# A change to a kernel

A Trainium2 kernel in raw Bass. Each change is traced through the code before it is run; then its result is given, and at the end why.

## The inputs

From the reference program:

~~~python
kernel_name = 'mk_seq_postln_d1_jaxref_r4_20d2d7'
~~~

The reference program's inputs, by name, type and shape:

~~~text
L0_attn_x: float32 [16, 512, 512]
L0_attn_W_to_kv: float32 [128, 512]
L0_attn_W_compress: float32 [64, 128]
L0_attn_ln_gamma: float32 [64]
L0_attn_ln_beta: float32 [64]
L0_attn_W_q_comp: float32 [64, 64]
L0_attn_W_kv_comp: float32 [128, 64]
L0_attn_W_comp2lat: float32 [128, 64]
L0_attn_W_out_res: float32 [512, 128]
L0_attn_b_out_res: float32 [512]
L0_ffn_gate_w: float32 [64, 512]
L0_ffn_w_gate: float32 [64, 512, 256]
L0_ffn_w_up: float32 [64, 512, 256]
L0_ffn_w_down: float32 [64, 256, 512]
~~~

## The kernel

This version passes the check below. Parts that the changes do not touch are left out, as marked.

~~~python
from contextlib import ExitStack
import concourse.bass as bass
from concourse import mybir
F32 = mybir.dt.float32
BF16 = mybir.dt.bfloat16
F16 = mybir.dt.float16
I32 = mybir.dt.int32
U32 = mybir.dt.uint32
ALU = mybir.AluOpType
ACT = mybir.ActivationFunctionType
AX = mybir.AxisListType
P = 128
SEQS, SEQ, D = 16, 512, 512
TOKENS = SEQS * SEQ
LAT, DC = 128, 64
E, TOPK, CAP, FF = 64, 8, 256, 256
KD = D // P
KF = FF // P
JT = SEQ // P
PAIRS = SEQS // 2
TILES = 2 * JT
HALVES = CAP // P
BLOCKS = E * HALVES
ROW = D + E
DUMMY = CAP
EPS = 1e-5
# ... lines 27 to 36 stand in the diff
    total = nc.dram_tensor("running_sum", [TOKENS + DUMMY, D], F32, kind="Internal").ap()
    ctx = ExitStack()
    sems = {}
    places = []
    def sb(name, shape, dt=F32):
        return ctx.enter_context(nc.sbuf_tensor(name, shape, dt))
    def S(name):
        return sems[name]
    def wait(eng, name, per, q, k):
        value = q * per + k
        if isinstance(value, int) and value <= 0:
            return
        eng.wait_ge(S(name), value)
    def wait_apart(eng, *waits):
        for name, per, q, k in waits:
            wait(eng, name, per, q, k)
        if not all(isinstance(q, int) for _, _, q, _ in waits):
# ... lines 54 to 60 left out
    def tile_at(p, m, lag):
        d = m - lag
        return p + d // TILES, d % TILES
    def live(q):
        return not isinstance(q, int) or 0 <= q < PAIRS
    with ctx:
        rope_sb = sb("rope_sb", [P, 4, SEQ])
        ident = sb("ident", [P, P])
# ... lines 69 to 74 left out
        local_id = sb("local_id", [P, TILES])
# ... lines 76 to 79 left out
        scrap_v = sb("scrap_v", [P, 64])
        scrap_p = sb("scrap_p", [P, 64])
# ... lines 82 to 94 stand in the diff
        w_in_mean = sb("w_in_mean", [P, KD])
        bias_cols = sb("bias_cols", [P, KD])
        bias_rep = sb("bias_rep", [P, KD, P])
        bias_gate = sb("bias_gate", [P, E])
        minus_one = sb("minus_one", [P, 1])
        xT_sb = sb("xT_sb", [P, KD, TILES * P])
        x_sb = sb("x_sb", [P, TILES, D])
        x1_sb = sb("x1_sb", [P, TILES, D])
        c_sq = sb("c_sq", [P, TILES, DC])
        c_ssq = sb("c_ssq", [P, TILES])
        c_var = sb("c_var", [P, TILES])
        c_rstd = sb("c_rstd", [P, TILES])
        c_norm = sb("c_norm", [P, TILES, DC])
        chT = sb("chT", [P, SEQ])
        turned = sb("turned", [P, 4, SEQ])
        qT = sb("qT", [P, SEQ])
        kT = sb("kT", [P, SEQ])
        v_sb = sb("v_sb", [P, JT, P])
        neg_max = sb("neg_max", [P, TILES])
        exp_sum = sb("exp_sum", [P, TILES])
# ... lines 115 to 122 stand in the diff
        y_var = sb("y_var", [P, 2])
        y_negmean = sb("y_negmean", [P, 2])
        y_rstd = sb("y_rstd", [P, TILES])
        y_shift = sb("y_shift", [P, TILES])
        x_gate_in = sb("x_gate_in", [P, TILES, E])
        x_gate = sb("x_gate", [P, TILES, E])
        o_gate = sb("o_gate", [P, TILES, E])
# ... lines 130 to 140 left out
        earlier = sb("earlier", [P, E], BF16)
# ... lines 142 to 152 left out
        hot_block = sb("hot_block", [P, 2, TOPK, P, 2], F16)
# ... lines 154 to 176 left out
        bank = [ctx.enter_context(nc.psum_tensor(f"bank{i}", [P, 512], F32)) for i in range(8)]
        FINAL = 4
        ROUNDS3 = TOKENS // (FINAL * P)
        for name in (
            "bias_gate_ps", "bias_loaded", "c_norm_done", "c_rstd_done", "c_sq_done", "c_ssq_done",
            "c_var_done", "chT_done", "chT_ps", "choice_sum", "chosen_done", "compressed", "const_done",
            "const_loaded", "dummy_stored", "earlier_done", "exp_done", "f_mv_done", "f_rstd_done",
            "f_stats_done", "f_var_done", "final_done", "folded", "gate_centred", "gate_done",
# ... lines 185 to 198 stand in the diff
        ):
            sems[name] = ctx.enter_context(nc.semaphore(name))
        for m in range(TILES):
            for name in ("x_loaded%d" % m, "x1_stored%d" % m):
                sems[name] = ctx.enter_context(nc.semaphore(name))
# ... lines 204 to 209 stand in the diff
            with eng.Fori(3, PAIRS - 1) as p:
                body(p)
# ... lines 212 to 221 left out
        def _(sp):
# ... lines 223 to 225 left out
            def load_xT(q):
                sp.dma_start(xT_sb[:, :, :].rearrange("p k n -> p (k n)"),
                             xT_t[bass.ds(q, 1), :, :].rearrange("a p n -> p (a n)")
                             ).then_inc(S("xT_loaded"), 16)
# ... lines 230 to 238 left out
            sp.dma_start(gate_sb[:, :, :], gateT.rearrange("(k p) e -> p k e", p=P)).then_inc(S("gate_loaded"), 16)
# ... lines 240 to 242 left out
            sp.dma_start(ident[:, :], const[0, :, :]).then_inc(S("const_loaded"), 16)
# ... lines 244 to 246 left out
            for b in range(2):
                part = slice(DC * b, DC * b + DC)
                sp.dma_start(proj[part, :, part], w_proj.rearrange("c p n -> p c n")).then_inc(S("const_loaded"), 16)
                sp.dma_start(gamma_sb[part, :], gamma).then_inc(S("const_loaded"), 16)
                sp.dma_start(beta_sb[part, :], beta).then_inc(S("const_loaded"), 16)
            sp.dma_start(bias_sb[:, :], bias[0:1, :].to_broadcast([P, D])).then_inc(S("bias_loaded"), 16)
# ... lines 253 to 257 left out
            sp.dma_start(local_id[:, :], const[10, :, 0:TILES]).then_inc(S("route_loaded"), 16)
            sp.wait_ge(S("zeros_ready"), 1)
            for h in range(DUMMY // P):
                rows = slice(TOKENS + h * P, TOKENS + (h + 1) * P)
                sp.dma_start(table[rows, 0:D], zeros[:, :]).then_inc(S("dummy_stored"), 16)
                sp.dma_start(table[rows, D:ROW], zeros[:, 0:E]).then_inc(S("dummy_stored"), 16)
# ... lines 264 to 272 stand in the diff
                        wait(sp, "x1_done", TILES, q, t + 1)
                        sp.dma_start(row_t[bass.ds(q, 1), slot_of(t), :, 0:D].rearrange("a p d -> p (a d)"),
                                     x1_sb[:, t, :]).then_inc(S("x1_stored%d" % t), 16)
                        sp.dma_start(sum_t[bass.ds(q, 1), slot_of(t), :, :].rearrange("a p d -> p (a d)"),
                                     x1_sb[:, t, :]).then_inc(S("x1_stored%d" % t), 16)
                    q, t = tile_at(p, m, LAG_OUT + 1)
                    if live(q) and (not isinstance(q, int) or q + 1 < PAIRS):
                        wait(sp, "res_done", TILES, q, t + 1)
# ... lines 281 to 328 left out
        def _(pe):
# ... lines 330 to 353 left out
            for k in range(KD):
                last = nc.tensor.matmul(bank[5][:, 0:E], bias_rep[:, k, :], gate_sb[:, k, :],
                                        start=(k == 0), stop=(k == KD - 1))
# ... lines 357 to 359 left out
            pe.wait_ge(S("folded"), 1)
# ... lines 361 to 366 stand in the diff
                            wait(pe, "qk_ready", 2, p, 2)
                        wait(pe, "exp_done", TILES, p, m - 1)
                        s_ps = bank[2 + m % 2]
                        n = P * (j + 1)
                        part = slice(DC * b, DC * b + DC)
                        nc.tensor.matmul(s_ps[:, 0:n], qT[part, P * j:P * (j + 1)], kT[part, 0:n],
                                         start=True, stop=False)
                        nc.tensor.matmul(s_ps[:, P * j:n], ident_h[:, :], causal_h[:, :],
# ... lines 375 to 410 stand in the diff
                        wait(pe, "earlier_done", 1, q3, 1)
                        wait(pe, "ids_done", 1, q3, 0)
                        pos = bank[7][:, :].rearrange("p (t e) -> p t e", e=E)
                        nc.tensor.matmul(pos, before_h[:, :], chosen[:, :, :], start=True, stop=False)
                        for s in range(TILES - 1):
                            n = TILES - 1 - s
                            nc.tensor.matmul(pos[:, s + 1:TILES, :], ones_h[:, :],
                                             chosen[:, s:s + 1, :].to_broadcast([P, n, E]),
                                             start=False, stop=False)
                        nc.tensor.matmul(pos, ones_h[:, :], earlier[:, None, :].to_broadcast([P, TILES, E]),
                                         start=False, stop=True).then_inc(S("pos_ps"), 1)
                    if 3 <= m <= 6 and live(q3):
                        c = m - 3
                        wait(pe, "hot_done", 4, q3, c + 1)
                        for i in range(2 * TOPK):
                            last = nc.tensor.matmul(bank[7][:, 0:BLOCKS], hot_place[:, c % 2, i // 2, :, i % 2],
                                                    hot_block[:, c % 2, i // 2, :, i % 2],
                                                    start=(c == 0 and i == 0), stop=(c == 3 and i == 2 * TOPK - 1))
# ... lines 429 to 459 stand in the diff
                            wait(pe, "chT_done", 1, q1, 1)
                            nc.tensor.matmul(bank[1][:, :], proj[:, 0, :], chT[:, :], start=True, stop=True
                                             ).then_inc(S("proj_ps"), 1)
                            nc.tensor.matmul(bank[0][:, :], proj[:, 1, :], chT[:, :], start=True, stop=True
                                             ).then_inc(S("proj_ps"), 1)
                        if m == 6:
                            wait(pe, "turned_done", 4, q1, 1)
                            nc.tensor.matmul(bank[1][:, :], proj[:, 2, :], chT[:, :], start=True, stop=True
                                             ).then_inc(S("proj_ps"), 1)
                            wait(pe, "turned_done", 4, q1, 2)
                            nc.tensor.matmul(bank[0][:, :], proj[:, 3, :], chT[:, :], start=True, stop=True
# ... lines 471 to 478 stand in the diff
                    if live(q):
# ... lines 480 to 495 stand in the diff
                wait(pe, "gathered%d" % r, 32, g, 32)
                for i in range(2):
                    wait(pe, "xgT_done%d" % i, 2, g, r)
                    for kk in range(2):
                        for h in range(HALVES):
                            k = 2 * i + kk
                            at = CAP * kk + P * h
# ... lines 503 to 505 left out
            def up(g, r):
                wait(pe, "gu_loaded%d" % r, 16, g, 16)
                wait(pe, "xgT_done0", 2, g, r + 1)
                wait(pe, "xgT_done1", 2, g, r + 1)
                wait(pe, "h_done", 2, g, r)
                for u in range(2):
                    for f in range(KF):
                        for k in range(KD):
                            at = 2 * FF * k + FF * u + P * f
# ... lines 515 to 541 left out
        def _(dve):
# ... lines 543 to 559 left out
            nc.vector.tensor_add(w_in[:, :, :], w_in[:, :, :], w_in_ps).then_inc(S("w_in_done"), 1)
# ... lines 561 to 563 left out
            nc.vector.tensor_copy(w_out[:, :], bank[1][:, :]).then_inc(S("w_out_done"), 1)
# ... lines 565 to 580 left out
            nc.vector.tensor_copy(ramp_h[:, :, :], const_f[:, 4, :, None].to_broadcast([P, P, 2])
                                  ).then_inc(S("const_done"), 1)
            def body(p):
                for m in range(TILES):
                    if live(p):
                        wait(dve, "scores_done", TILES, p, m + 1)
# ... lines 587 to 629 stand in the diff
                                wait(dve, "qk_ready", 2, q1, 0)
                                nc.vector.tensor_mul(turned[:, i, :], bank[1 - i % 2][:, :], rope_sb[:, i, :]
                                                     ).then_inc(S("turned_done"), 1)
                    q3 = p - 2
                    if live(q3):
                        if m == 0:
                            wait(dve, "pos_ps", 1, q3, 1)
                            wait(dve, "slot_done", 1, q3, 0)
# ... lines 638 to 644 left out
                            wait(dve, "choice_sum", 1, q3, 1)
                            nc.vector.tensor_add(earlier[:, :], earlier[:, :], c_choice[:, :]).then_inc(S("earlier_done"), 1)
                        if m == 1:
                            wait_apart(dve, ("slot_done", 1, q3, 1))
# ... lines 649 to 651 left out
                            wait(dve, "slot8_done", 1, q3, 1)
                            nc.vector.tensor_scalar(slot_i[:, :, :], slot8[:, :, :], -1.0, None, ALU.add
                                                    ).then_inc(S("slot_i_done"), 1)
                            wait(dve, "slot_i_done", 1, q3, 1)
# ... lines 656 to 658 left out
                            wait(dve, "split_done", 1, q3, 1)
                            nc.vector.tensor_copy(block_h[:, :, :], block_i[:, :, :])
                            nc.vector.tensor_copy(place_h[:, :, :], place_i[:, :, :]).then_inc(S("split_f_done"), 1)
                        if 2 <= m <= 5:
                            c = m - 2
                            if c == 0:
                                wait(dve, "split_f_done", 1, q3, 1)
                            if c >= 2:
                                wait(dve, "hot_used", 4, q3, c - 1)
                            ramp = ramp_h[:, None, :, :].to_broadcast([P, TOPK, P, 2])
                            for hot, number in ((hot_place, place_h), (hot_block, block_h)):
                                by_two = number[:, 2 * c:2 * c + 2, :].rearrange("p s (h w) -> p (s h) w", w=2)
                                last = nc.vector.tensor_tensor(hot[:, c % 2, :, :, :], ramp,
# ... lines 672 to 683 stand in the diff
                                                           pair_base[:, 0:1].to_broadcast([P, BLOCKS]),
                                                           ALU.is_gt, ALU.mult)
                            nc.vector.tensor_add(ids_t[:, :], ids[:, :], bank[7][:, 0:BLOCKS]).then_inc(S("id_part_done"), 1)
# ... lines 687 to 695 stand in the diff
                            wait(dve, "l_exp_done", 1, q3, 0)
                            nc.vector.tensor_sub(l_cen[:, :, :], logits[:, :, :],
                                                 l_max[:, :, None].to_broadcast([P, TILES, E])).then_inc(S("l_cen_done"), 1)
                            wait(dve, "l_cen_done", 1, q3, 1)
                            nc.vector.tensor_scalar_max(l_cen[:, :, :], l_cen[:, :, :], LOG_TINY).then_inc(S("l_ready"), 1)
                        if m == 6:
                            wait(dve, "l_exp_done", 1, q3, 1)
                            nc.vector.reduce_sum(l_sum[:, :], l_exp[:, :, :], AX.X).then_inc(S("l_sum_done"), 1)
                            wait(dve, "l_sum_done", 1, q3, 1)
                            wait(dve, "probs_done", 1, q3, 0)
# ... lines 706 to 709 left out
                        if m == 7:
                            if isinstance(q3, int) and q3 == 0:
                                dve.wait_ge(S("dummy_stored"), 16 * 3 * (DUMMY // P))
                            wait_apart(dve, ("top8_done", 1, q3, 1))
# ... lines 714 to 716 left out
                            wait(dve, "l_left_done", 1, q3, 1)
                            wait(dve, "pos_ps", 1, q3, 0)
                            nc.vector.tensor_scalar(chosen[:, :, :], l_left[:, :, :], 0.5 * TAKEN, None, ALU.is_lt
                                                    ).then_inc(S("chosen_done"), 1)
                            wait(dve, "chosen_done", 1, q3, 1)
# ... lines 722 to 730 left out
            nc.vector.tensor_scalar(rows_u[:, :], ids_t[:, :], -1.0, None, ALU.add).then_inc(S("rows_step"), 1)
# ... lines 732 to 738 left out
            def evac(g, r):
                wait(dve, "xgT_ps", 4, g, 2 * r + 2)
                wait(dve, "up_ps", 4, g, 2 * r - 2)
                nc.vector.tensor_copy(xgT[:, r, 2:4, :].rearrange("p k c -> p (k c)"), bank[1][:, :]
                                      ).then_inc(S("xgT_done1"), 1)
# ... lines 744 to 760 left out
            def scale(g, r):
# ... lines 762 to 791 left out
            def final(g):
                for r in range(2):
# ... lines 794 to 804 left out
                    for s in range(FINAL):
                        last = nc.vector.tensor_scalar(x1_sb[:, FINAL * r + s, :], buf[:, s, :], f_mv[:, s, 0:1],
                                                f_rstd[:, s:s + 1], ALU.subtract, ALU.mult)
# ... lines 808 to 811 left out
        @block.scalar
# ... lines 813 to 818 stand in the diff
                        wait(act, "inv_done", TILES, p, m - 7)
                        n = P * (m // 2 + 1)
                        nc.scalar.activation(probs[:, m % 2, 0:n], bank[2 + m % 2][:, 0:n], ACT.Exp,
                                             bias=neg_max[:, m:m + 1], accum_out=exp_sum[:, m:m + 1]
                                             ).then_inc(S("exp_done"), 1)
# ... lines 824 to 863 stand in the diff
                        wait(act, "x1_stored%d" % t, 32, q, 0)
# ... lines 865 to 871 stand in the diff
            act.wait_ge(S("const_loaded"), 16 * 9)
            rounds(act, body)
            def evac(g, r):
                wait(act, "xgT_ps", 4, g, 2 * r + 1)
                wait(act, "up_ps", 4, g, 2 * r - 2)
                nc.scalar.copy(xgT[:, r, 0:2, :].rearrange("p k c -> p (k c)"), bank[0][:, :]
                               ).then_inc(S("xgT_done0"), 1)
# ... lines 879 to 882 left out
            def scale(g, r):
# ... lines 884 to 886 left out
                nc.scalar.activation(ye[:, HALVES * r, :], bank[4][:, :], ACT.Copy,
                                     scale=w_slot[:, HALVES * r:HALVES * r + 1]).then_inc(S("y_read0"), 1)
# ... lines 889 to 902 left out
        def _(pool):
# ... lines 904 to 907 left out
            def body(p):
                for m in range(TILES):
                    if live(p):
                        wait(pool, "x_loaded%d" % m, 16, p, 16)
                        nc.gpsimd.tensor_tensor(x_sb[:, m, :], x_sb[:, m, :], bias_sb[:, :], ALU.add
                                                ).then_inc(S("xb_done"), 1)
                    if m == 0 and live(p - 2):
                        wait(pool, "slot_sum", 1, p - 2, 1)
# ... lines 916 to 929 stand in the diff
                                                    ).then_inc(S("x_gate_done"), 1)
                        if live(p - 1):
                            wait(pool, "l_raw_done", 1, p - 1, 1)
                            wait(pool, "l_cen_done", 1, p - 1, 0)
# ... lines 934 to 939 stand in the diff
                        wait(pool, "mv_done", TILES, q, t + 1)
                        wait(pool, "shift_done", TILES, q, t - 1)
                        nc.gpsimd.tensor_tensor(y_var[:, t % 2:t % 2 + 1], y_mv[:, t, 1:2], eps_add[:, 0:1], ALU.add)
                        nc.gpsimd.tensor_tensor(y_negmean[:, t % 2:t % 2 + 1], y_mv[:, t, 0:1], minus_one[:, :], ALU.mult
# ... lines 944 to 950 left out
                        nc.gpsimd.tensor_tensor(y_shift[:, at:at + 1], y_negmean[:, t % 2:t % 2 + 1],
                                                y_rstd[:, at:at + 1], ALU.mult).then_inc(S("shift_done"), 1)
                    if m == 3 and live(p + 1):
                        wait(pool, "c_var_done", 1, p + 1, 1)
                        wait(pool, "c_norm_done", 1, p + 1, 0)
                        nc.gpsimd.tensor_tensor(c_rstd[:, :], c_var[:, :], eps_pow[:, :], ALU.pow
                                                ).then_inc(S("c_rstd_done"), 1)
                    if m == 6 and live(p - 1):
                        wait(pool, "l_inv_done", 1, p - 1, 1)
                        wait(pool, "probs_stored", 16, p - 1, 0)
# ... lines 961 to 973 stand in the diff
                    wait(pool, "scrap_written", 4, g - 3, 1)
# ... lines 975 to 981 left out
            def scatter(g, r):
                wait_apart(pool, ("added%d" % (1 - r), 32, g, 32 * r), ("y_read0", 2, g, r + 1),
                           ("y_read1", 2, g, r + 1))
                for h in range(HALVES):
                    nc.gpsimd.indirect_dma_start(
# ... lines 987 to 989 left out
                        bounds_check=TOKENS + DUMMY - 1, compute_op=ALU.add).then_inc(S("added%d" % r), 16)
# ... lines 991 to 1007 left out
            with pool.Fori(0, ROUNDS3 // 2) as g:
                for r in range(2):
                    wait(pool, "f_mv_done", 2, g, r + 1)
                    nc.gpsimd.tensor_tensor(f_var[:, :], f_mv[:, :, 1], eps_add[:, 0:FINAL], ALU.add).then_inc(S("f_var_done"), 1)
# ... lines 1012 to 1014 left out
def constants():
# ... lines 1016 to 1021 left out
    scale = f(DC ** -0.5)
# ... lines 1023 to 1070 left out
~~~

## The check

Each version is built for the chip and then run in the instruction-level simulator with its race detector on. The run must end, and the outputs must be finite and agree with the reference within bounds. A version can fail by a data race, a semaphore race, a deadlock, NaN or inf, wrong values, a read of memory that it has not written, or a refusal by the build. The simulator fills memory that was never written with NaN and refuses most reads of bytes that still belong to an earlier tile.

## Change 1, to the kernel above

~~~diff
--- before.py
+++ after.py
@@ -27,10 +27,8 @@
 LOG_TINY = -104.0
 TAKEN = -1e30
 LAG_PROBS = 1
-LAG_NORM = 2
-LAG_OT = 3
-LAG_OUT = 4
-LAG_X1 = 6
+LAG_OUT = 2
+LAG_X1 = 4
 def attention_router_moe(nc, xT, x, w_kv, w_compT, gamma, beta, w_proj, w_c2l, w_resT, bias, bias_col, gateT,
                          w_experts, rope, const, out):
     table = nc.dram_tensor("token_table", [TOKENS + DUMMY, ROW], F32, kind="Internal").ap()
@@ -82,13 +80,13 @@
         bias_sb = sb("bias_sb", [P, D])
         gamma_sb = sb("gamma_sb", [P, 1])
         beta_sb = sb("beta_sb", [P, 1])
-        gate_sb = sb("gate_sb", [P, KD, E])
         proj = sb("proj", [P, 5, P])
         w_kv_sb = sb("w_kv_sb", [LAT, D])
         w_comp_sb = sb("w_comp_sb", [LAT, DC])
         w_c2l_sb = sb("w_c2l_sb", [LAT, 2 * DC])
         w_sum = sb("w_sum", [LAT, D])
-        w_in = sb("w_in", [P, KD, DC])
+        w_x = sb("w_x", [P, KD, DC + E])
+        w_in, gate_sb = w_x[:, :, 0:DC], w_x[:, :, DC:DC + E]
         w_out = sb("w_out", [P, D])
         w_outT = sb("w_outT", [P, KD, P])
         w_out_gate = sb("w_out_gate", [P, E])
@@ -115,8 +113,7 @@
         exp_inv = sb("exp_inv", [P, TILES])
         probs = sb("probs", [P, 2, SEQ])
         probsT = sb("probsT", [P, 2, SEQ])
-        o_sb = sb("o_sb", [P, 2, P])
-        oT = sb("oT", [P, 2, P])
+        oT = sb("oT", [P, P])
         y_sb = sb("y_sb", [P, 4, D])
         y_stats = sb("y_stats", [P, 2, 6])
         y_mv = sb("y_mv", [P, TILES, 2])
@@ -185,14 +182,14 @@
             "gate_loaded", "gate_sum_ps", "h_done", "hot_done", "hot_ones", "hot_used", "id_part_done",
             "ids_done", "inv_done", "l_cen_done", "l_exp_done", "l_inv_done", "l_left_done", "l_max_done",
             "l_raw_done", "l_ready", "l_sum_done", "logits_done", "logits_ps", "logits_scaled", "max_done",
-            "mv_done", "oT_done", "oT_ps", "o_done", "o_ps", "out_ps", "pos_ps", "probsT_done", "probsT_ps",
+            "mv_done", "oT_done", "o_ps", "out_ps", "pos_ps", "probsT_done", "probsT_ps",
             "probs_done", "probs_stored", "proj_ps", "proj_zero", "qk_ready", "res_done", "route_loaded",
             "rows_ready", "rows_step", "rstd_done", "scores_done", "scrap_written", "shift_done",
             "slot8_done", "slot_done", "slot_i_done", "slot_sum", "split_done", "split_f_done", "started",
             "stats_done", "top8_done", "turned_done", "up_ps", "v_done", "v_ps", "w_fold2_loaded",
             "w_fold_loaded", "w_in_done", "w_in_ps", "w_in_shift", "w_in_sum", "w_new_done", "w_outT_done",
             "w_outT_ps", "w_out_done", "w_out_gate_ps", "w_out_ps", "w_slot_done", "w_sum_done", "x1_done",
-            "xT_loaded", "x_gate_done", "x_gate_ps", "x_gate_read", "xb_done", "xgT_done0", "xgT_done1",
+            "xT_loaded", "x_gate_done", "x_gate_read", "xb_done", "xgT_done0", "xgT_done1",
             "xgT_ps", "y_done", "y_read0", "y_read1", "y_var_done", "zeros_ready", "gu_loaded0",
             "gu_loaded1", "dn_loaded0", "dn_loaded1", "sum_loaded0", "sum_loaded1", "out_stored0",
             "out_stored1", "gathered0", "gathered1", "added0", "added1",
@@ -204,6 +201,12 @@
         block = ctx.enter_context(nc.Block())
         def slot_of(m):
             return (m % 2) * JT + m // 2
+        def wide(b):
+            return bank[b][:, :].rearrange("p (j w) -> p j w", w=DC + E)
+        def of_seq(tensor, b):
+            if len(tensor.shape) == 2:
+                return tensor[:, :].rearrange("p (j two) -> p j two", two=2)[:, :, b]
+            return tensor[:, :, :].rearrange("p (j two) c -> p j two c", two=2)[:, :, b, :]
         def rounds(eng, body):
             for p in (-1, 0, 1, 2):
                 body(p)
@@ -264,9 +267,9 @@
                 sp.dma_start(total[rows, :], zeros[:, :]).then_inc(S("dummy_stored"), 16)
             def body(p):
                 for m in range(TILES):
-                    if m == 4 and live(p + 2) and (not isinstance(p, int) or p + 2 >= 1):
+                    if m == 3 and live(p + 2) and (not isinstance(p, int) or p + 2 >= 1):
                         if not isinstance(p, int) or p + 2 < PAIRS:
-                            wait(sp, "x_gate_ps", 1, p + 1, 1)
+                            wait(sp, "compressed", 2, p + 1, 2)
                             load_xT(p + 2)
                     q, t = tile_at(p, m, LAG_X1)
                     if live(q):
@@ -361,6 +364,14 @@
             pe.wait_ge(S("const_done"), 5)
             def body(p):
                 for m in range(TILES):
+                    q, t = tile_at(p, m, LAG_PROBS)
+                    if live(q):
+                        wait(pe, "exp_done", TILES, q, t + 1)
+                        wait(pe, "probsT_done", TILES, q, t)
+                        for i in range(t // 2 + 1):
+                            last = nc.tensor.transpose(bank[4][:, P * i:P * (i + 1)],
+                                                       probs[:, t % 2, P * i:P * (i + 1)], ident[:, :])
+                        last.then_inc(S("probsT_ps"), 1)
                     j, b = m // 2, m % 2
                     if live(p):
                         if m == 0:
@@ -375,36 +386,14 @@
                                          start=False, stop=True).then_inc(S("scores_done"), 1)
                     q, t = tile_at(p, m, LAG_OUT)
                     if live(q):
-                        wait(pe, "oT_done", JT, q, t // 2 + 1)
+                        part = slice(DC * (t % 2), DC * (t % 2) + DC)
+                        wait(pe, "oT_done", TILES, q, t + 1)
                         wait(pe, "res_done", TILES, q, t)
-                        part = slice(DC * (t % 2), DC * (t % 2) + DC)
-                        nc.tensor.matmul(bank[6][:, :], oT[part, (t // 2) % 2, :], w_out[part, :],
+                        nc.tensor.matmul(bank[6][:, :], oT[part, :], w_out[part, :],
                                          start=True, stop=True).then_inc(S("out_ps"), 1)
-                    if live(q):
-                        q2, t2 = tile_at(p, m, LAG_NORM)
-                        if live(q2):
-                            wait(pe, "o_done", TILES, q2, t2 + 1)
                         wait(pe, "logits_done", TILES, q, t)
-                        part = slice(DC * (t % 2), DC * (t % 2) + DC)
-                        nc.tensor.matmul(bank[5][:, 384:384 + E], oT[part, (t // 2) % 2, :], w_out_gate[part, :],
+                        nc.tensor.matmul(bank[5][:, 2 * P:2 * P + E], oT[part, :], w_out_gate[part, :],
                                          start=True, stop=True).then_inc(S("logits_ps"), 1)
-                    q, t = tile_at(p, m, LAG_PROBS)
-                    if live(q):
-                        wait(pe, "exp_done", TILES, q, t + 1)
-                        wait(pe, "probsT_done", TILES, q, t)
-                        for i in range(t // 2 + 1):
-                            last = nc.tensor.transpose(bank[4][:, P * i:P * (i + 1)],
-                                                       probs[:, t % 2, P * i:P * (i + 1)], ident[:, :])
-                        last.then_inc(S("probsT_ps"), 1)
-                    if m % 2 == 1:
-                        q, t = tile_at(p, m, LAG_OT)
-                        if live(q):
-                            wait(pe, "o_done", TILES, q, t + 2)
-                            q7, t7 = tile_at(p, m, LAG_OUT)
-                            if live(q7):
-                                wait(pe, "logits_done", TILES, q7, t7 + 1)
-                            nc.tensor.transpose(bank[5][:, 256:384], o_sb[:, (t // 2) % 2, :], ident[:, :]
-                                                ).then_inc(S("oT_ps"), 1)
                     q3 = p - 2
                     if m == 0 and live(q3):
                         wait(pe, "chosen_done", 1, q3, 1)
@@ -429,31 +418,26 @@
                         last.then_inc(S("hot_used"), 1)
                     q1 = p + 1
                     if live(q1):
-                        if m in (0, 1):
+                        if m <= 2:
                             if m == 0:
                                 wait(pe, "xT_loaded", 16, q1, 16)
                                 wait(pe, "turned_done", 4, q1, 0)
-                            for n in range(4 * m, 4 * m + 4):
-                                at = P * slot_of(n)
+                            for s in range(3 * m, min(3 * m + 3, TILES)):
+                                if s == JT:
+                                    wait(pe, "v_done", 1, q1, 0)
+                                at = (s % JT) * (DC + E)
                                 for k in range(KD):
-                                    last = nc.tensor.matmul(bank[0][:, DC * n:DC * (n + 1)],
-                                                            xT_sb[:, k, at:at + P], w_in[:, k, :],
+                                    last = nc.tensor.matmul(bank[s // JT][:, at:at + DC + E],
+                                                            xT_sb[:, k, P * s:P * (s + 1)], w_x[:, k, :],
                                                             start=(k == 0), stop=(k == KD - 1))
-                            last.then_inc(S("compressed"), 1)
-                        if m == 3:
-                            wait(pe, "v_done", 1, q1, 0)
-                            for n in range(TILES):
-                                for k in range(KD):
-                                    last = nc.tensor.matmul(bank[1][:, E * n:E * (n + 1)],
-                                                            xT_sb[:, k, P * n:P * (n + 1)], gate_sb[:, k, :],
-                                                            start=(k == 0), stop=(k == KD - 1))
-                            last.then_inc(S("x_gate_ps"), 1)
-                        if m == 5:
+                                if s % JT == JT - 1:
+                                    last.then_inc(S("compressed"), 1)
+                        if m == 4:
                             wait(pe, "c_norm_done", 1, q1, 1)
-                            wait(pe, "x_gate_read", 1, q1, 1)
-                            for j in range(JT):
-                                last = nc.tensor.transpose(bank[1][:, P * j:P * (j + 1)],
-                                                           c_norm[:, 2 * j:2 * j + 2, :].rearrange("p t c -> p (t c)"),
+                            wait(pe, "x_gate_read", 2, q1, 2)
+                            for i in range(JT):
+                                last = nc.tensor.transpose(bank[0][:, P * i:P * (i + 1)],
+                                                           c_norm[:, 2 * i:2 * i + 2, :].rearrange("p t c -> p (t c)"),
                                                            ident[:, :])
                             last.then_inc(S("chT_ps"), 1)
                         if m == 5:
@@ -471,8 +455,8 @@
                                              ).then_inc(S("proj_ps"), 1)
                         if m == 7:
                             wait(pe, "turned_done", 4, q1, 3)
-                            for j in range(JT):
-                                last = nc.tensor.matmul(bank[1][:, P * j:P * (j + 1)], chT[:, P * j:P * (j + 1)],
+                            for i in range(JT):
+                                last = nc.tensor.matmul(bank[1][:, P * i:P * (i + 1)], chT[:, P * i:P * (i + 1)],
                                                         proj[:, 4, :], start=True, stop=True)
                             last.then_inc(S("v_ps"), 1)
                     q, t = tile_at(p, m, LAG_PROBS)
@@ -480,16 +464,14 @@
                         if t == 0:
                             wait(pe, "v_done", 1, q, 1)
                         wait(pe, "probsT_done", TILES, q, t + 1)
-                        for name, per, lag in (("o_done", 1, LAG_NORM), ("logits_done", 1, LAG_OUT),
-                                               ("oT_done", 2, LAG_OT + (m + 1) % 2)):
-                            q5, t5 = tile_at(p, m, lag)
-                            if live(q5):
-                                wait(pe, name, TILES // per, q5, t5 // per + 1)
-                        j, b = t // 2, t % 2
-                        at = P * (j % 2) + DC * b
-                        for i in range(j + 1):
-                            last = nc.tensor.matmul(bank[5][:, at:at + DC], probsT[:, t % 2, P * i:P * (i + 1)],
-                                                    v_sb[:, i, DC * b:DC * (b + 1)], start=(i == 0), stop=(i == j))
+                        wait(pe, "oT_done", TILES, q, t)
+                        q5, t5 = tile_at(p, m, LAG_OUT)
+                        if live(q5):
+                            wait(pe, "logits_done", TILES, q5, t5 + 1)
+                        for i in range(t // 2 + 1):
+                            last = nc.tensor.matmul(bank[5][:, P * (t % 2):P * (t % 2 + 1)], v_sb[:, i, :],
+                                                    probsT[:, t % 2, P * i:P * (i + 1)],
+                                                    start=(i == 0), stop=(i == t // 2))
                         last.then_inc(S("o_ps"), 1)
             rounds(pe, body)
             def tokens_in(g, r):
@@ -587,43 +569,31 @@
                         wait(dve, "exp_done", TILES, p, m - 7)
                         nc.vector.tensor_reduce(neg_max[:, m:m + 1], bank[2 + m % 2][:, 0:P * (m // 2 + 1)],
                                                 AX.X, ALU.max, negate=True).then_inc(S("max_done"), 1)
-                    q, t = tile_at(p, m, LAG_NORM)
+                    q, t = tile_at(p, m, LAG_PROBS)
                     if live(q):
                         wait(dve, "exp_done", TILES, q, t + 1)
                         nc.vector.reciprocal(exp_inv[:, t:t + 1], exp_sum[:, t:t + 1]).then_inc(S("inv_done"), 1)
-                        wait(dve, "inv_done", TILES, q, t + 1)
-                        wait(dve, "o_ps", TILES, q, t + 1)
-                        wait(dve, "oT_ps", JT, q, t // 2 - 1)
-                        at = P * ((t // 2) % 2) + DC * (t % 2)
-                        nc.vector.tensor_scalar(o_sb[:, (t // 2) % 2, DC * (t % 2):DC * (t % 2 + 1)],
-                                                bank[5][:, at:at + DC], exp_inv[:, t:t + 1], None, ALU.mult
-                                                ).then_inc(S("o_done"), 1)
                     q, t = tile_at(p, m, LAG_OUT)
                     if live(q):
                         wait(dve, "out_ps", TILES, q, t + 1)
                         wait(dve, "xb_done", TILES, q, t + 1)
                         wait(dve, "x1_done", TILES, q, t - 3)
-                        nc.vector.tensor_add(y_sb[:, t % 4, :], bank[6][:, :], x_sb[:, t, :]).then_inc(S("res_done"), 1)
+                        wait(dve, "inv_done", TILES, q, t + 1)
+                        nc.vector.scalar_tensor_tensor(y_sb[:, t % 4, :], bank[6][:, :], exp_inv[:, t:t + 1],
+                                                       x_sb[:, t, :], ALU.mult, ALU.add).then_inc(S("res_done"), 1)
                         wait(dve, "res_done", TILES, q, t + 1)
                         nc.vector.bn_stats(y_stats[:, t % 2, :], y_sb[:, t % 4, :]).then_inc(S("stats_done"), 1)
                         wait_apart(dve, ("stats_done", TILES, q, t + 1))
                         nc.vector.bn_aggr(y_mv[:, t, :], y_stats[:, t % 2, :]).then_inc(S("mv_done"), 1)
                     q1 = p + 1
                     if live(q1):
-                        c_ps = bank[0][:, :].rearrange("p (t c) -> p t c", c=DC)
                         if m == 3:
-                            wait(dve, "c_sq_done", 1, q1, 1)
+                            wait(dve, "c_sq_done", 2, q1, 2)
                             nc.vector.reduce_sum(c_ssq[:, :], c_sq[:, :, :], AX.X).then_inc(S("c_ssq_done"), 1)
                             wait(dve, "c_ssq_done", 1, q1, 1)
                             wait(dve, "c_rstd_done", 1, q1, 0)
                             nc.vector.tensor_scalar(c_var[:, :], c_ssq[:, :], 1.0 / DC, EPS, ALU.mult, ALU.add
                                                     ).then_inc(S("c_var_done"), 1)
-                        if m == 4:
-                            wait(dve, "c_rstd_done", 1, q1, 1)
-                            wait(dve, "chT_ps", 1, q1, 0)
-                            nc.vector.tensor_mul(c_norm[:, :, :], c_ps,
-                                                 c_rstd[:, :, None].to_broadcast([P, TILES, DC])
-                                                 ).then_inc(S("c_norm_done"), 1)
                         if m in (5, 6):
                             for i in (2 * (m - 5), 2 * (m - 5) + 1):
                                 wait(dve, "proj_ps", 4, q1, i + 1)
@@ -672,12 +642,6 @@
                                                                by_two[:, :, None, :].to_broadcast([P, TOPK, P, 2]),
                                                                ALU.is_equal)
                             last.then_inc(S("hot_ones"), 1)
-                            wait(dve, "hot_ones", 4, q3, c + 1)
-                            for s in (2 * c, 2 * c + 1):
-                                at = (s % 2) * (TOPK // 2)
-                                part = hot_block[:, c % 2, at:at + TOPK // 2, :, :].rearrange("p h n w -> p (h n w)")
-                                last = nc.vector.tensor_scalar(part, part, local_id[:, s:s + 1], None, ALU.mult)
-                            last.then_inc(S("hot_done"), 1)
                         if m == 7:
                             wait(dve, "hot_used", 4, q3, 4)
                             nc.vector.scalar_tensor_tensor(id_part[:, :], bank[7][:, 0:BLOCKS], 0.0,
@@ -687,9 +651,16 @@
                             wait(dve, "id_part_done", 1, q3, 1)
                             nc.vector.tensor_scalar_add(pair_base[:, :], pair_base[:, :], float(TILES * P))
                             nc.vector.tensor_add(ids[:, :], ids_t[:, :], id_part[:, :]).then_inc(S("ids_done"), 1)
+                    if m == 3 and live(q1):
+                        wait(dve, "c_rstd_done", 1, q1, 1)
+                        wait(dve, "chT_ps", 1, q1, 0)
+                        for b in range(2):
+                            last = nc.vector.tensor_mul(of_seq(c_norm, b), wide(b)[:, :, 0:DC],
+                                                        of_seq(c_rstd, b)[:, :, None].to_broadcast([P, JT, DC]))
+                        last.then_inc(S("c_norm_done"), 1)
                     q3 = p - 1
                     if live(q3):
-                        if m == 5:
+                        if m == 4:
                             wait(dve, "logits_scaled", 1, q3, 1)
                             nc.vector.reduce_max(l_max[:, :], logits[:, :, :], AX.X).then_inc(S("l_max_done"), 1)
                             wait(dve, "l_max_done", 1, q3, 1)
@@ -813,6 +784,12 @@
         def _(act):
             def body(p):
                 for m in range(TILES):
+                    q, t = tile_at(p, m, LAG_PROBS)
+                    if live(q):
+                        wait(act, "probsT_ps", TILES, q, t + 1)
+                        wait(act, "o_ps", TILES, q, t - 1)
+                        n = P * (t // 2 + 1)
+                        nc.scalar.copy(probsT[:, t % 2, 0:n], bank[4][:, 0:n]).then_inc(S("probsT_done"), 1)
                     if live(p):
                         wait(act, "max_done", TILES, p, m + 1)
                         wait(act, "probsT_ps", TILES, p, m - 1)
@@ -824,40 +801,10 @@
                     q, t = tile_at(p, m, LAG_OUT)
                     if live(q):
                         wait(act, "logits_ps", TILES, q, t + 1)
+                        wait(act, "inv_done", TILES, q, t + 1)
                         wait(act, "l_raw_done", 1, q, 0)
-                        nc.scalar.copy(o_gate[:, slot_of(t), :], bank[5][:, 384:384 + E]).then_inc(S("logits_done"), 1)
-                    q, t = tile_at(p, m, LAG_PROBS)
-                    if live(q):
-                        wait(act, "probsT_ps", TILES, q, t + 1)
-                        wait(act, "o_ps", TILES, q, t - 1)
-                        n = P * (t // 2 + 1)
-                        nc.scalar.copy(probsT[:, t % 2, 0:n], bank[4][:, 0:n]).then_inc(S("probsT_done"), 1)
-                    if m % 2 == 1:
-                        q, t = tile_at(p, m, LAG_OT)
-                        if live(q):
-                            wait(act, "oT_ps", JT, q, t // 2 + 1)
-                            wait(act, "out_ps", TILES, q, t - 2)
-                            nc.scalar.copy(oT[:, (t // 2) % 2, :], bank[5][:, 256:384]).then_inc(S("oT_done"), 1)
-                    if m == 0 and live(p):
-                        wait(act, "v_ps", 1, p, 1)
-                        wait(act, "o_ps", TILES, p, 0)
-                        nc.scalar.copy(v_sb[:, :, :].rearrange("p j c -> p (j c)"), bank[1][:, :]
-                                       ).then_inc(S("v_done"), 1)
-                    if m == 2 and live(p + 1):
-                        wait(act, "compressed", 2, p + 1, 2)
-                        wait(act, "c_ssq_done", 1, p + 1, 0)
-                        nc.scalar.activation(c_sq[:, :, :].rearrange("p t c -> p (t c)"), bank[0][:, :], ACT.Square
-                                             ).then_inc(S("c_sq_done"), 1)
-                    if m == 4 and live(p + 1):
-                        wait(act, "x_gate_ps", 1, p + 1, 1)
-                        wait(act, "x_gate_done", 1, p + 1, 0)
-                        nc.scalar.copy(x_gate_in[:, :, :].rearrange("p t e -> p (t e)"), bank[1][:, :]
-                                       ).then_inc(S("x_gate_read"), 1)
-                    if m == 5 and live(p + 1):
-                        wait(act, "chT_ps", 1, p + 1, 1)
-                        wait(act, "v_ps", 1, p + 1, 0)
-                        nc.scalar.activation(chT[:, :], bank[1][:, :], ACT.Identity, bias=beta_sb[:, :],
-                                             scale=gamma_sb[:, :]).then_inc(S("chT_done"), 1)
+                        nc.scalar.activation(o_gate[:, slot_of(t), :], bank[5][:, 2 * P:2 * P + E], ACT.Copy,
+                                             scale=exp_inv[:, t:t + 1]).then_inc(S("logits_done"), 1)
                     q, t = tile_at(p, m, LAG_X1)
                     if live(q):
                         wait(act, "shift_done", TILES, q, t + 1)
@@ -865,7 +812,43 @@
                         nc.scalar.activation(x1_sb[:, t, :], y_sb[:, t % 4, :], ACT.Identity,
                                              bias=y_shift[:, slot_of(t):slot_of(t) + 1],
                                              scale=y_rstd[:, slot_of(t):slot_of(t) + 1]).then_inc(S("x1_done"), 1)
-                    if m == 5 and live(p - 1):
+                    if 2 <= m <= 5 and live(p - 2):
+                        c = m - 2
+                        wait(act, "hot_ones", 4, p - 2, c + 1)
+                        for s in (2 * c, 2 * c + 1):
+                            at = (s % 2) * (TOPK // 2)
+                            part = hot_block[:, c % 2, at:at + TOPK // 2, :, :].rearrange("p h n w -> p (h n w)")
+                            last = nc.scalar.activation(part, part, ACT.Copy, scale=local_id[:, s:s + 1])
+                        last.then_inc(S("hot_done"), 1)
+                    q, t = tile_at(p, m, LAG_PROBS)
+                    if live(q):
+                        wait(act, "o_ps", TILES, q, t + 1)
+                        wait(act, "logits_ps", TILES, q, t - 1)
+                        part = slice(DC * (t % 2), DC * (t % 2) + DC)
+                        nc.scalar.copy(oT[part, :], bank[5][part, P * (t % 2):P * (t % 2 + 1)]
+                                       ).then_inc(S("oT_done"), 1)
+                    if m == 0 and live(p):
+                        wait(act, "v_ps", 1, p, 1)
+                        wait(act, "o_ps", TILES, p, 0)
+                        nc.scalar.copy(v_sb[:, :, :].rearrange("p j c -> p (j c)"), bank[1][:, :]
+                                       ).then_inc(S("v_done"), 1)
+                    if m in (1, 2) and live(p + 1):
+                        wait(act, "compressed", 2, p + 1, m)
+                        wait(act, "c_ssq_done", 1, p + 1, 0)
+                        nc.scalar.activation(of_seq(c_sq, m - 1), wide(m - 1)[:, :, 0:DC], ACT.Square
+                                             ).then_inc(S("c_sq_done"), 1)
+                    if m == 3 and live(p + 1):
+                        wait(act, "compressed", 2, p + 1, 2)
+                        wait(act, "x_gate_done", 1, p + 1, 0)
+                        for b in range(2):
+                            nc.scalar.copy(x_gate_in[:, JT * b:JT * (b + 1), :], wide(b)[:, :, DC:DC + E]
+                                           ).then_inc(S("x_gate_read"), 1)
+                    if m == 4 and live(p + 1):
+                        wait(act, "chT_ps", 1, p + 1, 1)
+                        wait(act, "v_ps", 1, p + 1, 0)
+                        nc.scalar.activation(chT[:, :], bank[0][:, :], ACT.Identity, bias=beta_sb[:, :],
+                                             scale=gamma_sb[:, :]).then_inc(S("chT_done"), 1)
+                    if m == 4 and live(p - 1):
                         wait(act, "l_ready", 1, p - 1, 1)
                         wait(act, "probs_done", 1, p - 1, 0)
                         nc.scalar.activation(l_exp[:, :, :], l_cen[:, :, :], ACT.Exp).then_inc(S("l_exp_done"), 1)
@@ -916,14 +899,14 @@
                         wait(pool, "slot8_done", 1, p - 2, 0)
                         nc.gpsimd.tensor_tensor(slot[:, :, :], slot_at[:, :, :], fits[:, :, :], ALU.mult
                                                 ).then_inc(S("slot_done"), 1)
-                    if m == 4:
+                    if m == 2:
                         if live(p - 1):
                             wait(pool, "logits_done", TILES, p - 1, TILES)
                             wait(pool, "logits_scaled", 1, p - 1, 0)
                             nc.gpsimd.tensor_tensor(l_raw[:, :, :], o_gate[:, :, :], x_gate[:, :, :], ALU.add
                                                     ).then_inc(S("l_raw_done"), 1)
                         if live(p):
-                            wait(pool, "x_gate_read", 1, p, 1)
+                            wait(pool, "x_gate_read", 2, p, 2)
                             wait(pool, "l_raw_done", 1, p, 0)
                             nc.gpsimd.tensor_tensor(x_gate[:, :, :], x_gate_in[:, :, :],
                                                     bias_gate[:, None, :].to_broadcast([P, TILES, E]), ALU.add
@@ -934,6 +917,13 @@
                             nc.gpsimd.tensor_tensor(logits[:, :, :], l_raw[:, :, :],
                                                     y_rstd[:, :, None].to_broadcast([P, TILES, E]), ALU.mult
                                                     ).then_inc(S("logits_scaled"), 1)
+                    if m == 7 and live(p + 1):
+                        wait(pool, "scores_done", TILES, p, TILES)
+                        wait(pool, "turned_done", 4, p + 1, 4)
+                        nc.gpsimd.tensor_tensor(qT[:, :], turned[:, 0, :], turned[:, 1, :], ALU.add
+                                                ).then_inc(S("qk_ready"), 1)
+                        nc.gpsimd.tensor_tensor(kT[:, :], turned[:, 2, :], turned[:, 3, :], ALU.add
+                                                ).then_inc(S("qk_ready"), 1)
                     q, t = tile_at(p, m, LAG_OUT)
                     if live(q):
                         at = slot_of(t)
@@ -961,13 +951,6 @@
                         nc.gpsimd.tensor_tensor(r_probs[:, :, :], l_exp[:, :, :],
                                                 l_inv[:, :, None].to_broadcast([P, TILES, E]), ALU.mult
                                                 ).then_inc(S("probs_done"), 1)
-                    if m == 7 and live(p + 1):
-                        wait(pool, "scores_done", TILES, p, TILES)
-                        wait(pool, "turned_done", 4, p + 1, 4)
-                        nc.gpsimd.tensor_tensor(qT[:, :], turned[:, 0, :], turned[:, 1, :], ALU.add
-                                                ).then_inc(S("qk_ready"), 1)
-                        nc.gpsimd.tensor_tensor(kT[:, :], turned[:, 2, :], turned[:, 3, :], ALU.add
-                                                ).then_inc(S("qk_ready"), 1)
             rounds(pool, body)
             def gather(g, r):
                 if not isinstance(g, int):
~~~

### Trace

1. Hunks in order.
   - Lags: LAG_OUT 4→2, LAG_X1 6→4. LAG_NORM and LAG_OT are removed.
   - `w_x` [P,KD,128] holds `w_in` and `gate_sb` as slices.
   - `o_sb` is gone and `oT` is [P,P]. Semaphores `oT_ps`, `o_done`, `x_gate_ps` are gone.
   - Helpers `wide(b)` and `of_seq` are added.
   - SP: the xT load moves to m=3 behind `compressed`.
   - PE: the probs transpose (bank 4) goes first. Out (bank 6) and logits (bank 5, columns 256:320) use lag 2. Compress and gate are fused into banks 0/1 over m=0..2. chT goes to bank 0 at m=4. The o matmul is transposed into bank 5, columns 0:256.
   - DVE: reciprocal at lag 1, residual by `scalar_tensor_tensor`, `c_norm` at m=3 from banks 0 and 1, hot multiply removed, l_max at m=4.
   - ACT: reordered, takes the hot multiply, scaled logits, `c_sq` in halves, `x_gate_in` from banks 0 and 1 at m=3, chT at m=4.
   - Pool: the m=4 block moves to m=2, and the qT/kT sums move ahead of the y block.

2. Transposed o values. Output partition is the v column (128 of them) and column is the query token. ACT takes `bank[5][part, ...]` with part = 64*(t%2), the same layout the old transpose gave. Division by `exp_sum` moves after the product, and token is the partition in both bank 6 and the logits, so `exp_inv[:, t:t+1]` scales the right rows.

3. Does bank 5 collide? The o matmul of tile t waits `oT_done` q*8+t and `logits_done` for tile t-1 (m-2), so both ACT reads are over. The logits matmul of tile t waits `oT_done` t+1, the newest o read. ACT reads follow `o_ps` or `logits_ps`. At m=3: logits tile 1, then o tile 2 waits `logits_done` 8p+2. Closed.

4. `oT` halves: ACT writes tile t over tile t-2 after `logits_ps` 8q+t-1. The out matmul of t-2 precedes that logits matmul, and the Trainium skill says matmuls complete in program order. Closed by `wait(act, "logits_ps", TILES, q, t - 1)`.

5. `exp_inv` reuse: (q+1,t) is written after `exp_done` of (q+1,t), which ACT issues after its logits read of (q,t); ACT is strict FIFO. Both readers wait `inv_done` t+1. `exp_sum` is rewritten after `inv_done` 8p+m-7, the count reached when (p-1,m) is inverted.

6. Compress. m=0: s=0,1,2; m=1: 3,4,5; m=2: 6,7. `compressed` rises at s=3 and s=7, two per pair. Columns are 0,128,256,384, width 128, exactly one bank. Bank 0 is free after `turned_done` 4*q1. Bank 1 at s=4 waits `v_done` q1, given by ACT at m=0 of body p. Slot s is (b=s//4, j=s%4); `of_seq` maps it to tile 2j+b, and `x_gate_in` keeps slot order. Values agree.

7. xT reload: after `compressed` 2(p+1)+2, meaning every reader of xT_sb is done. For p=-1 the value is 2, reached in PE m=2. No cycle.

8. Hot multiply on ACT: it waits `hot_ones` 4q3+c+1. DVE overwrites a slot after `hot_used` c-1, which follows `hot_done`. `local_id` comes under `route_loaded`; the DVE wait for it is in left-out lines, and the old DVE read of it sat directly behind the same first `hot_ones`. ACT inherits that order. Scale by a [P,1] operand is legal.

9. Deadlock? At m=3 ACT needs `hot_ones` from DVE m=3, issued before DVE waits for `c_rstd_done`. Pool m=3 needs `mv_done` of tile 1, from earlier in DVE m=3. DVE needs `c_sq_done` 2 from ACT m=2, which needs PE m=2. PE m=4 needs `c_norm_done` and `x_gate_read` from m=3. ACT m=4 needs `l_ready` from DVE m=4, fed by Pool m=2, which needs `logits_done` of tile 7 from ACT m=1. DVE m=5 needs proj, which needs chT from ACT m=4. All chains go backwards in m or down one body.

10. Pool: at m=2 the logits scaling for p-1 precedes the y block for tile 0 of p, so `y_rstd` slot 0 is still the old pair's. The qT/kT move keeps both waits. y_sb's four slots keep a distance of 2 between lags and `x1_done` t-3.

11. Banks 0 and 1 between m=2 and m=4. Readers: ACT
   `nc.scalar.copy(x_gate_in[...], wide(b)[:, :, DC:DC + E])`
   waits `compressed` 2 and `x_gate_done` p+1. DVE
   `nc.vector.tensor_mul(of_seq(c_norm, b), wide(b)[:, :, 0:DC], ...)`
   waits `c_rstd_done` and `chT_ps` q1+0. Is either ordered behind the other? `x_gate_read` is awaited only by PE m=4 and Pool m=2 of the next body, and `c_norm_done` by PE m=4 and by Pool for the next pair. The `c_rstd_done` chain goes back to `c_sq_done`, ACT m=2, before this ACT copy. ACT's newest DVE input at m=3 is `hot_ones`, issued before `c_norm`. So neither read waits for the other, in any body with p+1 live, on the same banks and all four quadrants.

12. Before the change, the c_norm read used bank 0 and the gate read bank 1. Now they meet. The Trainium skill's PSUM page says ScalarE-read with VectorE-read on one bank and quadrant raises PSUM_COLLISION even at disjoint columns, and that readers get wrong data. Whether the detector counts two reads is not stated in the code.

13. Rest: `scalar_tensor_tensor` has one PSUM input. PE at m=4 overwrites bank 0 after both reads. proj on bank 1 at m=5 comes after the same waits. SBUF shrinks. Setup lines using `w_in` are partly left out and not judged.

14. Ranking: the only fault found is the unordered ACT and DVE pair on banks 0 and 1, present from p=-1, m=3. Everything else closes. The forecast is a bank conflict, with real doubt because both accesses only read.

Verdict before the run: it fails with a data race (chance of passing: 50 in 100).

### Result

The version failed with a data race.

~~~text
PsumBankConflict: PSUM bank conflict (core 0): DVE READ(bank0) and the earlier Activation READ(bank0) both use PSUM bank 0, partitions 0-31, and nothing orders them: the earlier instruction is Activation instruction #3 and engine DVE is only synchronized with Activation instructions through #2.
Prior Instruction I-3783 : ACT TensorCopy wait:S[compressed]>=2 out=[dt.float32@x_gate_in_set:[[512, 128], [1, 256]]] in=[dt.float32@bank0_set+64:[[512, 128], [128, 4], [1, 64]]]  update:S[x_gate_read]++1
Current Instruction I-2354 : DVE TensorTensor wait:S[c_rstd_done]>=1 out=[dt.float32@c_norm_set:[[512, 128], [128, 4], [1, 64]]] in=[dt.float32@bank0_set:[[512, 128], [128, 4], [1, 64]], dt.float32@c_rstd_set:[[8, 128], [2, 4], [0, 64]]] op=AluOpType.mult 
~~~

## Trying a fix

Steps 11 and 12 found it: Activation #3, update `x_gate_read`, reads bank 0; the DVE multiply waits only `c_rstd_done`>=1 and is synchronized through #2. The repair orders `c_norm` behind both gate copies, covering bank 1, so DVE awaits the existing count `x_gate_read` 2*q1+2.

~~~diff
--- before.py
+++ after.py
@@ -654,4 +654,5 @@
                     if m == 3 and live(q1):
                         wait(dve, "c_rstd_done", 1, q1, 1)
+                        wait(dve, "x_gate_read", 2, q1, 2)
                         wait(dve, "chT_ps", 1, q1, 0)
                         for b in range(2):
~~~

Both gate copies now complete before either `c_norm` read, on banks 0 and 1, in every body. The new risk is a cycle: ACT at m=3 needs `max_done`, `inv_done` and `hot_ones` from DVE, all issued before `c_norm`, and `x_gate_done` from Pool m=2, so none appears. Nothing is added to SBUF or the semaphore list. The remaining doubt is a second fault in reordered work that the first stop hid, including left-out lines. Chance of passing: 82 in 100.

The patched version passed the check.

The run confirms that one wait ends the conflict, with no deadlock and values within bounds; the patched version was not run on a chip. The patch cures the fault on both banks and keeps the whole change. It gives up the overlap of the gate copies with the `c_norm` multiplies, including the harmless one of bank 0's multiply with bank 1's copy, which a wait per bank would have kept.

## Why change 1 failed

The rule is that of step 12, from the Trainium skill's PSUM page, and the detector applies it to two reads as well. Before the change the two readers were kept apart by bank: the compressed values lay in `bank[0]` and the gate values in `bank[1]`, so no wait was needed. A chip would be harmed whenever the two reads overlap; that was not run.

The trace in hindsight. The forecast was right, by the right cause. Step 11 decided it and step 12 supplied the rule.

One detail in step 11 is false for the pair that failed: "ACT's newest DVE input at m=3 is `hot_ones`". That wait sits under `live(p - 2)`, so at p=-1, 0 and 1 it is never issued. The conclusion stands, since its absence only removes an order.

The result settles step 12's doubt: the detector does count two reads. The patched version's pass agrees with step 14, which found no other fault. Step 8 rested on left-out lines for `route_loaded`, and step 13 left the setup uses of `w_in` unjudged; the pass shows no fault in either.

To carry over. When two matmul results are packed into one PSUM bank, list every access to that bank and find an order, by a wait or a chain of waits, between each pair that comes from different engines and touches a common 32-partition quadrant, disjoint columns and read against read included.
